# A change to a kernel

A Trainium2 kernel in Tile. Each change is traced through the code before it is run; then its result is given, and at the end why.

## The inputs

From the reference program:

~~~python
kernel_name = 'mk_xattn_ffn_d1_seqx_r4_f78b94'
~~~

The reference program's inputs, by name, type and shape:

~~~text
x: float32 [4, 512, 256]
ctx_1024: float32 [4, 1024, 256]
mask_BxS2_ik0: int32 [4, 1024]
L0_xattn_w_q: float32 [256, 256]
L0_xattn_w_k: float32 [256, 256]
L0_xattn_w_v: float32 [256, 256]
L0_xattn_w_o: float32 [256, 256]
L0_ffn_ln1_weight: float32 [256]
L0_ffn_ln1_bias: float32 [256]
L0_ffn_ln2_weight: float32 [256]
L0_ffn_ln2_bias: float32 [256]
L0_ffn_qkv_weight: float32 [384, 256]
L0_ffn_proj_weight: float32 [256, 256]
L0_ffn_router_weight: float32 [8, 256]
L0_ffn_moe_w1: float32 [8, 256, 512]
L0_ffn_moe_w2: float32 [8, 512, 256]
~~~

## The kernel

This version passes the check below. Parts that the changes do not touch are left out, as marked.

~~~python
from contextlib import ExitStack
import concourse.bass as bass
import concourse.tile as tile
from concourse import mybir
from concourse._compat import with_exitstack
F32 = mybir.dt.float32
I32 = mybir.dt.int32
AF = mybir.ActivationFunctionType
ALU = mybir.AluOpType
AX = mybir.AxisListType
PSUM = bass.MemoryType.PSUM
P = 128
B, S, SK, D = 4, 512, 1024, 256
H, DK, KVH, REP = 16, 16, 4, 4
E, F = 8, 512
NQT = S // P
NKC = SK // P
NC = H // 4
KC = D // P
EPS = 1e-5
# ... lines 21 to 26 stand in the diff
C_DEN = C_ID + P
C_SPREAD = C_DEN + NC * H
C_KROWS = C_SPREAD + NC * P
C_QROW = C_KROWS + P
C_MAXROW = C_QROW + P
C_RANK = C_MAXROW + P
C_END = C_RANK + E
def _step(gens):
    for g in list(gens):
        if next(g, StopIteration) is StopIteration:
            gens.remove(g)
def _finish(gens):
    while gens:
        _step(gens)
@with_exitstack
def kernel_body(
    ctx: ExitStack,
    tc: tile.TileContext,
    x: bass.AP,
    ctxT: bass.AP,
    mask: bass.AP,
    wq: bass.AP,
    wk: bass.AP,
    wv: bass.AP,
    wo: bass.AP,
    ln1_w: bass.AP,
    ln1_b: bass.AP,
    ln2_w: bass.AP,
    ln2_b: bass.AP,
    qkv_w: bass.AP,
    proj_w: bass.AP,
    router_w: bass.AP,
    moe_w1: bass.AP,
    moe_w2: bass.AP,
    consts: bass.AP,
    out: bass.AP,
):
    nc = tc.nc
    cpool = ctx.enter_context(tc.tile_pool(name="cpool", bufs=1))
# ... lines 66 to 76 stand in the diff
    xt = cpool.tile([P, B, NQT, D], F32, name="xt")
    def layer_norm(pool, dst, src, n, tag):
        st = pool.tile([P, n, 6], F32, tag=f"st{tag}", name=f"st{tag}")
        mv = pool.tile([P, n, 2], F32, tag=f"mv{tag}", name=f"mv{tag}")
        rs = pool.tile([P, n], F32, tag=f"rs{tag}", name=f"rs{tag}")
        for i in range(n):
            nc.vector.bn_stats(st[:, i, :], src(i))
            nc.vector.bn_aggr(mv[:, i, :], st[:, i, :])
        nc.scalar.activation(rs, mv[:, :, 1], AF.Sqrt, bias=eps)
        nc.vector.reciprocal(rs, rs)
        for i in range(n):
            nc.vector.tensor_scalar(
                dst(i), src(i), mv[:, i, 0:1], rs[:, i : i + 1], ALU.subtract, ALU.mult
            )
    with ExitStack() as actx:
        wpool = actx.enter_context(tc.tile_pool(name="aw", bufs=1))
# ... lines 93 to 328 stand in the diff
    ps1 = ctx.enter_context(tc.tile_pool(name="fps1", bufs=2, space=PSUM))
    psu = ctx.enter_context(tc.tile_pool(name="fpsu", bufs=2, space=PSUM))
    psd = ctx.enter_context(tc.tile_pool(name="fpsd", bufs=2, space=PSUM))
    qkv_sb = wpool.tile([P, KC, 384], F32, name="qkv_sb")
    proj_sb = wpool.tile([P, KC, D], F32, name="proj_sb")
    router_sb = wpool.tile([P, KC, E], F32, name="router_sb")
    ln_sb = wpool.tile([P, 4, KC], F32, name="ln_sb")
    nc.sync.dma_start(out=qkv_sb, in_=qkv_w.rearrange("(c p) m -> p c m", p=P))
    for i, v in enumerate((ln1_w, ln1_b, ln2_w, ln2_b)):
        nc.scalar.dma_start(out=ln_sb[:, i, :], in_=v.rearrange("(c p) -> p c", p=P))
    nc.sync.dma_start(out=proj_sb, in_=proj_w.rearrange("(c p) m -> p c m", p=P))
    nc.scalar.dma_start(out=router_sb, in_=router_w.rearrange("(c p) m -> p c m", p=P))
    w1_sb, w2_sb = [], []
    for e in range(E):
        w1e = wpool.tile([P, KC, F], F32, name=f"w1_{e}")
        nc.sync.dma_start(out=w1e, in_=moe_w1[e].rearrange("(c p) f -> p c f", p=P))
        w2e = wpool.tile([P, F // P, D], F32, name=f"w2_{e}")
        nc.sync.dma_start(out=w2e, in_=moe_w2[e].rearrange("(c p) d -> p c d", p=P))
        w1_sb.append(w1e)
        w2_sb.append(w2e)
    xT, gates, acc = {}, {}, {}
    def transposed(dst, src, name, weight=None):
        for c in range(KC):
            ps = ps1.tile([P, 512], F32, tag="ps1", name=f"{name}_{c}")
            for b in range(B):
                nc.tensor.transpose(
                    ps[:, b * P : (b + 1) * P], src[:, b, c * P : (c + 1) * P], ident
                )
            if weight is None:
                nc.scalar.copy(dst[:, c, :], ps)
            else:
                nc.vector.tensor_scalar(
                    dst[:, c, :],
                    ps,
                    ln_sb[:, weight, c : c + 1],
                    ln_sb[:, weight + 1, c : c + 1],
                    ALU.mult,
                    ALU.add,
                )
    def before_experts(t):
        hid = p2.tile([P, B, D], F32, tag="hid", name=f"hid{t}")
        layer_norm(p2, lambda b: hid[:, b, :], lambda b: xt[:, b, t, :], B, "f")
        yield
        hn = p1.tile([P, B, D], F32, tag="hn", name=f"hn{t}")
        layer_norm(p2, lambda b: hn[:, b, :], lambda b: hid[:, b, :], B, "f")
        yield
        hT = p1.tile([P, KC, B * P], F32, tag="hT", name=f"hT{t}")
        transposed(hT, hn, f"psh{t}", 0)
        yield
        qkv = p2.tile([P, B, 384], F32, tag="qkv", name=f"qkv{t}")
        for b in range(B):
            ps = ps1.tile([P, 512], F32, tag="ps1", name=f"psq{t}_{b}")
            for c in range(KC):
                nc.tensor.matmul(
                    ps[:, :384],
                    hT[:, c, b * P : (b + 1) * P],
                    qkv_sb[:, c, :],
                    start=(c == 0),
                    stop=(c == KC - 1),
                )
            nc.scalar.copy(qkv[:, b, :], ps[:, :384])
        yield
        sc = p2.tile([P, B, B, H], F32, tag="sc", name=f"sc{t}")
        for i in range(B - 1):
            nc.gpsimd.memset(sc[:, i, i + 1 :, :], LOWEST)
        for i in range(B):
            pr = p2.tile([P, B, H, DK], F32, tag="pr", name=f"pr{t}_{i}")
            for j in range(i + 1):
                nc.gpsimd.tensor_tensor(
                    pr[:, j].rearrange("p (k r) d -> p k r d", r=REP),
                    qkv[:, i, 0:D].rearrange("p (k r d) -> p k r d", r=REP, d=DK),
                    qkv[:, j, D : D + KVH * DK]
                    .rearrange("p (k d) -> p k d", d=DK)
                    .unsqueeze(2)
                    .to_broadcast([P, KVH, REP, DK]),
                    ALU.mult,
                )
            nc.vector.tensor_reduce(sc[:, i, 0 : i + 1, :], pr[:, 0 : i + 1], AX.X, ALU.add)
            yield
        mx = p2.tile([P, B, H], F32, tag="fmx", name=f"fmx{t}")
        nc.vector.tensor_reduce(mx, sc.rearrange("p i j h -> p i h j"), AX.X, ALU.max)
        nc.vector.tensor_tensor(
            sc, sc, mx.unsqueeze(2).to_broadcast([P, B, B, H]), ALU.subtract
        )
        nc.scalar.activation(sc, sc, AF.Exp, scale=SCALE)
        sm = p2.tile([P, B, H], F32, tag="fsm", name=f"fsm{t}")
        nc.vector.tensor_reduce(sm, sc.rearrange("p i j h -> p i h j"), AX.X, ALU.add)
        nc.vector.reciprocal(sm, sm)
        nc.vector.tensor_tensor(
            sc, sc, sm.unsqueeze(2).to_broadcast([P, B, B, H]), ALU.mult
        )
        yield
        at = p1.tile([P, B, D], F32, tag="at", name=f"at{t}")
        for i in range(B):
            pr = p2.tile([P, B, H, DK], F32, tag="pr", name=f"pv{t}_{i}")
            for j in range(i + 1):
                nc.gpsimd.tensor_tensor(
# ... lines 426 to 428 left out
                    .unsqueeze(3)
                    .to_broadcast([P, KVH, REP, DK]),
                    qkv[:, j, D + KVH * DK :]
                    .rearrange("p (k d) -> p k d", d=DK)
                    .unsqueeze(2)
                    .to_broadcast([P, KVH, REP, DK]),
                    ALU.mult,
                )
            nc.vector.tensor_reduce(
                at[:, i, :],
                pr[:, 0 : i + 1].rearrange("p j h d -> p (h d) j"),
                AX.X,
                ALU.add,
            )
            yield
        aT = p1.tile([P, KC, B * P], F32, tag="aT", name=f"aT{t}")
        transposed(aT, at, f"psa{t}")
        yield
        for b in range(B):
            ps = ps1.tile([P, 512], F32, tag="ps1", name=f"psp{t}_{b}")
            for c in range(KC):
                nc.tensor.matmul(
                    ps[:, :D],
# ... lines 452 to 454 left out
                    stop=(c == KC - 1),
                )
            nc.vector.tensor_tensor(hid[:, b, :], ps[:, :D], hid[:, b, :], ALU.add)
        yield
        acc[t] = p2.tile([P, B, D], F32, tag="acc", name=f"acc{t}")
        nc.gpsimd.tensor_tensor(acc[t], xt[:, :, t, :], hid, ALU.add)
        hn = p1.tile([P, B, D], F32, tag="hn", name=f"hm{t}")
        layer_norm(p2, lambda b: hn[:, b, :], lambda b: hid[:, b, :], B, "f")
        yield
        xT[t] = p2.tile([P, KC, B * P], F32, tag="xT", name=f"xT{t}")
        transposed(xT[t], hn, f"psx{t}", 2)
        yield
        lg = p2.tile([P, B, E], F32, tag="lg", name=f"lg{t}")
        ps = ps1.tile([P, 512], F32, tag="ps1", name=f"psl{t}")
        for b in range(B):
            for c in range(KC):
                nc.tensor.matmul(
# ... lines 472 to 475 left out
                    stop=(c == KC - 1),
                )
        nc.vector.tensor_copy(lg.rearrange("p b e -> p (b e)"), ps[:, : B * E])
        one = [P, B, 1]
        full = [P, B, E]
        m = p2.tile(one, F32, tag="m", name=f"m{t}")
        nc.vector.tensor_reduce(m, lg, AX.X, ALU.max)
        nc.vector.tensor_tensor(lg, lg, m.to_broadcast(full), ALU.subtract)
        nc.scalar.activation(lg, lg, AF.Exp)
        nc.vector.tensor_reduce(m, lg, AX.X, ALU.add)
        nc.vector.reciprocal(m, m)
        nc.vector.tensor_tensor(lg, lg, m.to_broadcast(full), ALU.mult)
        yield
        left = p2.tile(full, F32, tag="left", name=f"left{t}")
        cand = p2.tile(full, F32, tag="cand", name=f"cand{t}")
        ranks = rank.unsqueeze(1).to_broadcast(full)
        def largest(dst, src):
            nc.vector.tensor_reduce(m, src, AX.X, ALU.max)
            nc.vector.tensor_tensor(cand, src, m.to_broadcast(full), ALU.is_equal)
            nc.vector.tensor_tensor(cand, cand, ranks, ALU.mult)
            nc.vector.tensor_reduce(m, cand, AX.X, ALU.max)
            nc.vector.tensor_tensor(dst, cand, m.to_broadcast(full), ALU.is_equal)
        first = p2.tile(full, F32, tag="first", name=f"first{t}")
        second = p2.tile(full, F32, tag="second", name=f"second{t}")
        largest(first, lg)
        nc.vector.scalar_tensor_tensor(left, first, -2.0, lg, ALU.mult, ALU.add)
        largest(second, left)
        nc.vector.tensor_tensor(first, first, second, ALU.add)
        gates[t] = p2.tile(full, F32, tag="gates", name=f"gates{t}")
        nc.vector.tensor_tensor(gates[t], lg, first, ALU.mult)
    def experts(t, behind):
        def down(e, hm):
            for b in range(B):
                ps = psd.tile([P, D], F32, tag="psd", name=f"psd{t}_{e}_{b}")
# ... lines 510 to 517 left out
                nc.vector.scalar_tensor_tensor(
# ... lines 519 to 522 left out
                    ALU.mult,
                    ALU.add,
                )
        last = None
        for e in range(E):
            hm = p2.tile([P, F // P, B * P], F32, tag="hm", name=f"hm{t}_{e}")
            for fp in range(F // P // 2):
                ps = psu.tile([P, 2, 512], F32, tag="psu", name=f"psu{t}_{e}_{fp}")
                for i in range(2):
                    f = 2 * fp + i
                    for c in range(KC):
                        nc.tensor.matmul(
# ... lines 535 to 538 left out
                            stop=(c == KC - 1),
                        )
                nc.scalar.activation(hm[:, 2 * fp : 2 * fp + 2, :], ps, AF.Gelu_apprx_tanh)
                _step(behind)
            if last is not None:
                down(*last)
            last = (e, hm)
            _step(behind)
        down(*last)
# ... lines 548 to 550 left out
    behind = [before_experts(0)]
    _finish(behind)
    for t in range(NQT):
        if t + 1 < NQT:
            behind.append(before_experts(t + 1))
        experts(t, behind)
        _finish(behind)
def _constants():
    import numpy as np
    c = np.zeros((P, C_END), np.float32)
    inv_freq = (1.0 / 10000.0 ** (np.arange(0, DK, 2, dtype=np.float32) / np.float32(DK))).astype(np.float32)
    angles = np.arange(SK, dtype=np.float32)[:, None] * inv_freq[None, :]
    cos, sin = np.cos(angles).T, np.sin(angles).T
    c[:, C_ID : C_ID + P] = np.eye(P, dtype=np.float32)
    c[:, C_RANK : C_RANK + E] = np.arange(E, 0, -1)
    for j in range(4):
        for d in range(DK):
            a, r = 32 * j + d, 32 * j + DK + d
            c[a, C_ROPE : C_ROPE + SK] = cos[d // 2]
            c[r, C_ROPE : C_ROPE + SK] = sin[d // 2] if d % 2 else -sin[d // 2]
            c[a, C_FOLD + a] = c[r, C_FOLD + a] = 1.0
            for g in range(NC):
                c[4 * g + j, C_SPREAD + g * P + a] = 1.0
        for g in range(NC):
            c[32 * j + DK, C_DEN + g * H + 4 * g + j] = 1.0
        one, mask = 32 * j + DK, 32 * j + DK + 1
        c[0, C_KROWS + mask] = c[1, C_KROWS + one] = 1.0
        c[0, C_QROW + mask] = 1.0
        c[j, C_MAXROW + one] = 1.0
    return c
def _paired(w):
    import numpy as np
    v = w.reshape(NC, 4, DK // 2, 2, D)
    return np.ascontiguousarray(
        np.stack([v, v[:, :, :, ::-1]], 2).reshape(NC, P, D).transpose(2, 0, 1)
    )
def _laid_out(inputs):
    import numpy as np
    a = {k: np.asarray(v) for k, v in inputs.items()}
    wo = np.zeros((NC, 4, 2 * DK, D), np.float32)
    wo[:, :, :DK] = a["L0_xattn_w_o"].T.reshape(NC, 4, DK, D)
    return {
        "x": a["x"],
        "ctxT": a["ctx_1024"].transpose(0, 2, 1),
        "mask": a["mask_BxS2_ik0"],
        "wq": _paired(a["L0_xattn_w_q"]),
        "wk": _paired(a["L0_xattn_w_k"]),
        "wv": a["L0_xattn_w_v"].T,
        "wo": wo.reshape(NC, P, D),
# ... lines 600 to 603 left out
        "qkv_w": a["L0_ffn_qkv_weight"].T,
        "proj_w": a["L0_ffn_proj_weight"].T,
        "router_w": a["L0_ffn_router_weight"].T,
# ... lines 607 to 610 left out
def kernel(**inputs):
    import concourse.bacc as bacc
    import numpy as np
    from concourse.bass_utils import run_bass_kernel_spmd
    nc = bacc.Bacc("TRN2", target_bir_lowering=False, num_devices=1)
    arrays, args = {}, []
    for name, a in _laid_out(inputs).items():
        a = np.ascontiguousarray(a)
        arrays[f"in_{name}_dram"] = a
        args.append(
            nc.dram_tensor(
                f"in_{name}_dram", a.shape, mybir.dt.from_np(a.dtype), kind="ExternalInput"
            ).ap()
        )
    args.append(nc.dram_tensor("out_0_dram", (B, S, D), F32, kind="ExternalOutput").ap())
    with tile.TileContext(nc) as tc:
        kernel_body(tc, *args)
    r = run_bass_kernel_spmd(nc, [arrays], core_ids=[0])
    return r.results[0]["out_0_dram"]
~~~

## The check

Each version is built for the chip and then run in the instruction-level simulator with its race detector on. The run must end, and the outputs must be finite and agree with the reference within bounds. A version can fail by a data race, a semaphore race, a deadlock, NaN or inf, wrong values, a read of memory that it has not written, or a refusal by the build. The simulator fills memory that was never written with NaN and refuses most reads of bytes that still belong to an earlier tile. Tile gives a tile its slot at its first write; tiles of one tag take their slots in the order in which the code first writes them, while other ready work may be reordered; a deadlock over slots is found when the kernel is built.

## Change 1, to the kernel above

~~~diff
--- before.py
+++ after.py
@@ -21,6 +21,13 @@
 SCALE = 0.25
 MASKED = -40000.0
 LOWEST = -3.0e38
+AHEAD = 10
+COMPUTE = {
+    mybir.EngineType.PE,
+    mybir.EngineType.Activation,
+    mybir.EngineType.DVE,
+    mybir.EngineType.Pool,
+}
 C_ROPE = 0
 C_FOLD = C_ROPE + SK
 C_ID = C_FOLD + P
@@ -66,11 +73,7 @@
     cst = cpool.tile([P, C_END], F32, name="cst")
     nc.sync.dma_start(out=cst, in_=consts)
     rope = cst[:, C_ROPE : C_ROPE + SK]
-    fold = cst[:, C_FOLD : C_FOLD + P]
     ident = cst[:, C_ID : C_ID + P]
-    krows = cst[0:2, C_KROWS : C_KROWS + P]
-    qrow = cst[0:1, C_QROW : C_QROW + P]
-    maxrow = cst[0:4, C_MAXROW : C_MAXROW + P]
     rank = cst[:, C_RANK : C_RANK + E]
     eps = cpool.tile([P, 1], F32, name="eps")
     nc.gpsimd.memset(eps, EPS)
@@ -93,236 +96,345 @@
         p1 = actx.enter_context(tc.tile_pool(name="a1", bufs=1))
         p2 = actx.enter_context(tc.tile_pool(name="a2", bufs=2))
         p3 = actx.enter_context(tc.tile_pool(name="a3", bufs=3))
-        ps1 = actx.enter_context(tc.tile_pool(name="aps1", bufs=3, space=PSUM))
-        pss = actx.enter_context(tc.tile_pool(name="apss", bufs=2, space=PSUM))
+        psw = actx.enter_context(tc.tile_pool(name="apsw", bufs=4, space=PSUM))
+        pss = actx.enter_context(tc.tile_pool(name="apss", bufs=3, space=PSUM))
         pso = actx.enter_context(tc.tile_pool(name="apso", bufs=1, space=PSUM))
-        ctx_sb, mask_sb = {}, {}
-        def load_batch(b):
-            ctx_sb[b] = p2.tile([P, KC, SK], F32, tag="ctx", name=f"ctx{b}")
-            nc.sync.dma_start(
-                out=ctx_sb[b], in_=ctxT[b].rearrange("(c p) s -> p c s", p=P)
-            )
-            mask_sb[b] = p1.tile([P, SK], I32, tag="mask", name=f"mask{b}")
-            nc.scalar.dma_start(out=mask_sb[b], in_=mask[b].partition_broadcast(P))
-        wk_sb = wpool.tile([P, KC, NC, P], F32, name="wk_sb")
-        wq_sb = wpool.tile([P, KC, NC, P], F32, name="wq_sb")
-        wv_sb = wpool.tile([P, KC, D], F32, name="wv_sb")
-        wo_sb = wpool.tile([P, NC, D], F32, name="wo_sb")
-        load_batch(0)
-        nc.scalar.dma_start(out=wk_sb, in_=wk.rearrange("(c p) g m -> p c g m", p=P))
-        nc.scalar.dma_start(out=wv_sb, in_=wv.rearrange("(c p) m -> p c m", p=P))
+        actx.enter_context(tc.manual_schedule(engines=COMPUTE))
+        def work(name):
+            return psw.tile([P, 512], F32, tag="w", name=name)
+        ctx_sb = {}
+        def load_ctx(b):
+            ctx_sb[b] = p1.tile([P, KC, SK], F32, tag="ctx", name=f"ctx{b}")
+            for h in range(2):
+                cols = slice(h * 512, (h + 1) * 512)
+                nc.sync.dma_start(
+                    out=ctx_sb[b][:, :, cols],
+                    in_=ctxT[b].rearrange("(c p) s -> p c s", p=P)[:, :, cols],
+                )
+        wkp_sb = wpool.tile([P, KC, NC, P], F32, name="wkp_sb")
+        wqp_sb = wpool.tile([P, KC, NC, P], F32, name="wqp_sb")
+        wkv_sb = wpool.tile([P, KC, 2 * D], F32, name="wkv_sb")
+        wo_sb = wpool.tile([P, KC, D], F32, name="wo_sb")
+        mask_sb = wpool.tile([B * NKC, P], I32, name="mask_sb")
+        nc.scalar.dma_start(out=wkp_sb, in_=wk.rearrange("(c p) g m -> p c g m", p=P))
+        nc.scalar.dma_start(
+            out=wkv_sb[:, :, D : 2 * D], in_=wv.rearrange("(c p) m -> p c m", p=P)
+        )
+        nc.scalar.dma_start(out=mask_sb, in_=mask.rearrange("b (k p) -> (b k) p", p=P))
+        nc.scalar.dma_start(out=wqp_sb, in_=wq.rearrange("(c p) g m -> p c g m", p=P))
+        load_ctx(0)
         for b in range(B):
             nc.sync.dma_start(out=xt[:, b], in_=x[b].rearrange("(t p) d -> p t d", p=P))
-        nc.scalar.dma_start(out=wq_sb, in_=wq.rearrange("(c p) g m -> p c g m", p=P))
-        nc.scalar.dma_start(out=wo_sb, in_=wo.rearrange("g p m -> p g m"))
-        ones = wpool.tile([1, S], F32, name="ones")
-        nc.gpsimd.memset(ones, 1.0)
-        xnT, vaug, roped, bias = {}, {}, {}, {}
-        k1, q2, o_raw = {}, {}, {}
-        def prepare_batch(b):
-            if b + 1 < B:
-                load_batch(b + 1)
-            roped[b] = p2.tile([P, SK], F32, tag="roped", name=f"roped{b}")
-            nc.vector.scalar_tensor_tensor(
-                roped[b], mask_sb[b], 0.0, rope, ALU.not_equal, ALU.mult
-            )
-            bias[b] = p2.tile([2, SK], F32, tag="bias", name=f"bias{b}")
-            nc.gpsimd.memset(bias[b], 1.0)
-            nc.vector.tensor_scalar(
-                bias[b][0:1, :], mask_sb[b][0:1, :], 0.0, MASKED, ALU.is_equal, ALU.mult
-            )
-            yield
-            vaug[b] = []
-            for kc in range(NKC):
-                va = p2.tile([P, H, 2 * DK], F32, tag="vaug", name=f"va{b}_{kc}", bufs=12)
-                nc.gpsimd.memset(va, 1.0)
-                ps = ps1.tile([P, 512], F32, tag="ps1", name=f"psv{b}_{kc}")
+        for h in range(H):
+            c, r = divmod(DK * h, P)
+            g, j = divmod(h, 4)
+            nc.sync.dma_start(
+                out=wo_sb[r : r + DK, c, :], in_=wo[g, 32 * j : 32 * j + DK, :]
+            )
+        for c in range(KC):
+            nc.gpsimd.tensor_copy(
+                wkv_sb[:, c, 0:D].rearrange("p (h d) -> p h d", d=DK),
+                wkp_sb[:, c].rearrange("p g (j s d) -> p (g j) s d", s=2, d=DK)[:, :, 0, :],
+            )
+        kaug = wpool.tile([P, 2, NKC, H, 2 * DK], F32, name="kaug")
+        vaug = wpool.tile([P, 2, NKC, H, 2 * DK], F32, name="vaug")
+        qaug = wpool.tile([P, 2, NQT, H, 2 * DK], F32, name="qaug")
+        for s in range(2):
+            nc.gpsimd.memset(kaug[:, s, :, :, DK:], 0.0)
+            nc.gpsimd.memset(kaug[:, s, :, :, DK : DK + 1], 1.0)
+            nc.gpsimd.memset(qaug[:, s, :, :, DK:], 0.0)
+            nc.gpsimd.memset(qaug[:, s, :, :, DK + 1 : DK + 2], 1.0)
+            nc.gpsimd.memset(vaug[:, s, :, :, DK:], 1.0)
+        fac = wpool.tile([P, NKC, 2 * DK], F32, name="fac")
+        ps = work("psfac")
+        for h in range(2):
+            for i in range(4):
+                kc = 4 * h + i
+                nc.tensor.transpose(
+                    ps[:, i * P : (i + 1) * P], rope[:, kc * P : (kc + 1) * P], ident
+                )
+            nc.vector.tensor_copy(
+                fac[:, 4 * h : 4 * h + 4, :],
+                ps.rearrange("p (i m) -> p i m", m=P)[:, :, 0 : 2 * DK],
+            )
+            ps = work("psfac2") if h == 0 else ps
+        keep = wpool.tile([B * NKC, P], F32, name="keep")
+        nc.vector.tensor_scalar(keep, mask_sb, 0.0, None, ALU.not_equal)
+        ps = work("psmask")
+        nc.tensor.transpose(ps[:, 0 : B * NKC], keep, ident[0 : B * NKC, 0 : B * NKC])
+        kept = wpool.tile([P, B * NKC], F32, name="kept")
+        nc.vector.tensor_copy(kept, ps[:, 0 : B * NKC])
+        lost = wpool.tile([P, B * NKC], F32, name="lost")
+        nc.vector.tensor_scalar(lost, kept, 0.0, MASKED, ALU.is_equal, ALU.mult)
+        st = wpool.tile([P, B * NQT, 6], F32, name="st")
+        mv = wpool.tile([P, B * NQT, 2], F32, name="mv")
+        rs = wpool.tile([P, B * NQT], F32, name="rs")
+        def statistics(b):
+            for i in range(b * NQT, (b + 1) * NQT):
+                nc.vector.bn_stats(st[:, i, :], xt[:, b, i % NQT, :])
+                nc.vector.bn_aggr(mv[:, i, :], st[:, i, :])
+        def roots(b0, b1):
+            r = rs[:, b0 * NQT : b1 * NQT]
+            nc.scalar.activation(r, mv[:, b0 * NQT : b1 * NQT, 1], AF.Sqrt, bias=eps)
+            nc.vector.reciprocal(r, r)
+        def rotate(engine, dst, src, f, name):
+            a = p2.tile([P, H, DK], F32, tag="ra", name=f"ra{name}")
+            r = p2.tile([P, H, DK], F32, tag="rb", name=f"rb{name}")
+            def over(x):
+                return x.unsqueeze(1).to_broadcast([P, H, x.shape[-1]])
+            engine.tensor_tensor(a, src, over(f[:, 0:DK]), ALU.mult)
+            for i in range(2):
+                engine.tensor_tensor(
+                    r[:, :, i::2],
+                    src[:, :, 1 - i :: 2],
+                    over(f[:, DK + i : 2 * DK : 2]),
+                    ALU.mult,
+                )
+            engine.tensor_tensor(dst, a, r, ALU.add)
+        kfac, xnT, on, onT = {}, {}, {}, {}
+        def mask_batch(b):
+            kfac[b] = p2.tile([P, NKC, 2 * DK], F32, tag="kfac", name=f"kfac{b}")
+            keys = slice(b * NKC, (b + 1) * NKC)
+            nc.gpsimd.tensor_tensor(
+                kfac[b],
+                fac,
+                kept[:, keys].unsqueeze(2).to_broadcast([P, NKC, 2 * DK]),
+                ALU.mult,
+            )
+            nc.gpsimd.tensor_copy(
+                kaug[:, b % 2, :, :, DK + 1],
+                lost[:, keys].unsqueeze(2).to_broadcast([P, NKC, H]),
+            )
+        def project_kv(b, kc):
+            if kc == 0:
+                mask_batch(b)
+            ps = work(f"pskv{b}_{kc}")
+            for c in range(KC):
+                nc.tensor.matmul(
+                    ps,
+                    ctx_sb[b][:, c, kc * P : (kc + 1) * P],
+                    wkv_sb[:, c, :],
+                    start=(c == 0),
+                    stop=(c == KC - 1),
+                )
+            ks = p2.tile([P, H, DK], F32, tag="ks", name=f"ks{b}_{kc}")
+            nc.scalar.copy(ks, ps[:, 0:D].rearrange("p (h d) -> p h d", d=DK))
+            nc.scalar.copy(
+                vaug[:, b % 2, kc, :, 0:DK], ps[:, D:].rearrange("p (h d) -> p h d", d=DK)
+            )
+            engine = nc.vector if b == 0 and kc % 3 else nc.gpsimd
+            rotate(engine, kaug[:, b % 2, kc, :, 0:DK], ks, kfac[b][:, kc, :], f"k{b}_{kc}")
+            if kc == NKC - 1 and b + 1 < B:
+                load_ctx(b + 1)
+        def normalize_x(b):
+            xn = p1.tile([P, NQT, D], F32, tag="xn", name=f"xn{b}")
+            for t in range(NQT):
+                i = b * NQT + t
+                nc.gpsimd.tensor_scalar(
+                    xn[:, t, :],
+                    xt[:, b, t, :],
+                    mv[:, i, 0:1],
+                    rs[:, i : i + 1],
+                    ALU.subtract,
+                    ALU.mult,
+                )
+            xnT[b] = p1.tile([P, KC, S], F32, tag="xnT", name=f"xnT{b}")
+            return xn
+        xn_of = {}
+        def transpose_x(b, c):
+            if c == 0:
+                xn_of[b] = normalize_x(b)
+            ps = work(f"psx{b}_{c}")
+            for t in range(NQT):
+                nc.tensor.transpose(
+                    ps[:, t * P : (t + 1) * P], xn_of[b][:, t, c * P : (c + 1) * P], ident
+                )
+            nc.scalar.copy(xnT[b][:, c, :], ps)
+        def project_q(b, half):
+            if half == 0:
+                nc.gpsimd.memset(qaug[:, b % 2, :, :, DK : DK + 1], 0.0)
+            ps = work(f"psq{b}_{half}")
+            for i in range(2):
+                t = 2 * half + i
                 for c in range(KC):
                     nc.tensor.matmul(
-                        ps[:, :D],
-                        ctx_sb[b][:, c, kc * P : (kc + 1) * P],
-                        wv_sb[:, c, :],
+                        ps[:, i * D : (i + 1) * D],
+                        xnT[b][:, c, t * P : (t + 1) * P],
+                        wqp_sb[:, c].rearrange("p g (j s d) -> p (g j) s d", s=2, d=DK)[:, :, 0, :],
                         start=(c == 0),
                         stop=(c == KC - 1),
                     )
-                nc.scalar.copy(
-                    va[:, :, 0:DK], ps[:, :D].rearrange("p (h d) -> p h d", d=DK)
-                )
-                vaug[b].append(va)
-                yield
-            xn = p1.tile([P, NQT, D], F32, tag="xn", name=f"xn{b}")
-            layer_norm(p2, lambda t: xn[:, t, :], lambda t: xt[:, b, t, :], NQT, "x")
-            xnT[b] = p2.tile([P, KC, S], F32, tag="xnT", name=f"xnT{b}")
-            yield
-            for c in range(KC):
-                ps = ps1.tile([P, 512], F32, tag="ps1", name=f"psx{b}_{c}")
-                for t in range(NQT):
-                    nc.tensor.transpose(
-                        ps[:, t * P : (t + 1) * P], xn[:, t, c * P : (c + 1) * P], ident
-                    )
-                nc.scalar.copy(xnT[b][:, c, :], ps)
-                yield
-        def prepare_heads(b, g):
+            qs = p1.tile([P, 2, H, DK], F32, tag="qs", name=f"qs{b}_{half}")
+            nc.scalar.copy(
+                qs.rearrange("p i h d -> p (i h d)"), ps
+            )
+            for i in range(2):
+                t = 2 * half + i
+                engine = nc.vector if b == 0 and i else nc.gpsimd
+                rotate(engine, qaug[:, b % 2, t, :, 0:DK], qs[:, i], fac[:, t, :], f"q{b}_{t}")
+        kT, q1, q2, mx, av, oraw = {}, {}, {}, {}, {}, {}
+        def columns(aug, b, i, g):
+            return aug[:, b % 2, i, 4 * g : 4 * g + 4, :].rearrange("p j d -> p (j d)")
+        def transpose_k(m, h):
+            b, g = divmod(m, NC)
+            if h == 0:
+                kT[m] = p3.tile([P, SK], F32, tag="kT", name=f"kT{m}")
+            ps = work(f"psk{m}_{h}")
+            for i in range(4):
+                nc.tensor.transpose(
+                    ps[:, i * P : (i + 1) * P], columns(kaug, b, 4 * h + i, g), ident
+                )
+            nc.scalar.copy(kT[m][:, h * 512 : (h + 1) * 512], ps)
+        def transpose_q(m, with_maximum):
+            b, g = divmod(m, NC)
+            name = f"q{1 + with_maximum}_{m}"
+            q = p2.tile([P, S], F32, tag=f"q{1 + with_maximum}", name=name)
+            ps = work(f"ps{name}")
+            for t in range(NQT):
+                nc.tensor.transpose(
+                    ps[:, t * P : (t + 1) * P], columns(qaug, b, t, g), ident
+                )
+            if with_maximum:
+                nc.vector.tensor_copy(q, ps)
+            else:
+                nc.scalar.copy(q, ps)
+            (q2 if with_maximum else q1)[m] = q
+        def maximum(m, c, j):
+            t, h = divmod(c, 2)
+            if c == 0 and m not in mx:
+                mx[m] = p2.tile([P, NQT, 4, 2], F32, tag="mx", name=f"mx{m}")
+            rows = slice(32 * j, 32 * j + 32)
+            ps = work(f"psm{m}_{c}_{j}")
+            nc.tensor.matmul(
+                ps,
+                q1[m][rows, t * P : (t + 1) * P],
+                kT[m][rows, h * 512 : (h + 1) * 512],
+                start=True,
+                stop=True,
+            )
+            nc.vector.tensor_reduce(mx[m][:, t, j, h : h + 1], ps, AX.X, ALU.max)
+        def maxima_done(m):
+            b, g = divmod(m, NC)
+            nc.vector.tensor_reduce(
+                qaug[:, b % 2, :, 4 * g : 4 * g + 4, DK], mx[m], AX.X, ALU.max, negate=True
+            )
+        ex = {}
+        def numerators(m, kc, j):
+            rows = slice(32 * j, 32 * j + 32)
+            ps = pss.tile([P, 512], F32, tag="s", name=f"pss{m}_{kc}_{j}")
+            nc.tensor.matmul(
+                ps,
+                kT[m][rows, kc * P : (kc + 1) * P],
+                q2[m][rows, :],
+                start=True,
+                stop=True,
+            )
+            ex[m, kc, j] = p2.tile([P, S], F32, tag="ex", name=f"ex{m}_{kc}_{j}", bufs=10)
+            nc.scalar.activation(ex[m, kc, j], ps, AF.Exp, scale=SCALE)
+        def products(m, kc):
+            b, g = divmod(m, NC)
+            if kc == 0:
+                av[m] = pso.tile([P, S], F32, tag="av", name=f"av{m}")
+            for j in range(4):
+                nc.tensor.matmul(
+                    av[m][32 * j : 32 * j + 32, :],
+                    vaug[:, b % 2, kc, 4 * g + j, :],
+                    ex.pop((m, kc, j)),
+                    start=(kc == 0),
+                    stop=(kc == NKC - 1),
+                )
+            if kc == NKC - 1:
+                oraw[m] = p2.tile([P, S], F32, tag="oraw", name=f"oraw{m}")
+                nc.scalar.copy(oraw[m], av[m])
+        def divide(m):
+            b, g = divmod(m, NC)
             if g == 0:
-                yield from prepare_batch(b)
-            k = p2.tile([P, SK], F32, tag="k1", name=f"k{b}_{g}")
-            for h in range(2):
-                cols = slice(h * 512, (h + 1) * 512)
-                ps = ps1.tile([P, 512], F32, tag="ps1", name=f"psk{b}_{g}_{h}")
+                on[b] = p2.tile([P, NQT, D], F32, tag="on", name=f"on{b}")
+            ps = work(f"psd{m}")
+            for t in range(NQT):
+                nc.tensor.transpose(
+                    ps[:, t * P : (t + 1) * P], oraw[m][:, t * P : (t + 1) * P], ident
+                )
+            o = ps.rearrange("p (t j d) -> p t j d", t=NQT, d=2 * DK)
+            rec = p2.tile([P, NQT, 4], F32, tag="rec", name=f"rec{m}")
+            nc.vector.reciprocal(rec, o[:, :, :, DK])
+            nc.vector.tensor_tensor(
+                on[b][:, :, 4 * g * DK : 4 * (g + 1) * DK].rearrange(
+                    "p t (j d) -> p t j d", d=DK
+                ),
+                o[:, :, :, 0:DK],
+                rec.unsqueeze(3).to_broadcast([P, NQT, 4, DK]),
+                ALU.mult,
+            )
+        def transpose_o(b, c):
+            if c == 0:
+                onT[b] = p1.tile([P, KC, S], F32, tag="onT", name=f"onT{b}")
+            ps = work(f"pso{b}_{c}")
+            for t in range(NQT):
+                nc.tensor.transpose(
+                    ps[:, t * P : (t + 1) * P], on[b][:, t, c * P : (c + 1) * P], ident
+                )
+            nc.scalar.copy(onT[b][:, c, :], ps)
+        def project_o(b, half):
+            ps = work(f"psp{b}_{half}")
+            for i in range(2):
+                t = 2 * half + i
                 for c in range(KC):
                     nc.tensor.matmul(
-                        ps,
-                        wk_sb[:, c, g, :],
-                        ctx_sb[b][:, c, cols],
+                        ps[:, i * D : (i + 1) * D],
+                        onT[b][:, c, t * P : (t + 1) * P],
+                        wo_sb[:, c, :],
                         start=(c == 0),
                         stop=(c == KC - 1),
                     )
-                sk = p2.tile([P, 512], F32, tag="sk", name=f"sk{b}_{g}_{h}")
-                nc.vector.tensor_tensor(sk, ps, roped[b][:, cols], ALU.mult)
-                yield
-                ps = ps1.tile([P, 512], F32, tag="ps1", name=f"psf{b}_{g}_{h}")
-                nc.tensor.matmul(ps, fold, sk, start=True, stop=False)
-                nc.tensor.matmul(ps, krows, bias[b][:, cols], start=False, stop=True)
-                nc.scalar.copy(k[:, cols], ps)
-                yield
-            ps = ps1.tile([P, 512], F32, tag="ps1", name=f"psq{b}_{g}")
-            for c in range(KC):
-                nc.tensor.matmul(
-                    ps,
-                    wq_sb[:, c, g, :],
-                    xnT[b][:, c, :],
-                    start=(c == 0),
-                    stop=(c == KC - 1),
-                )
-            sq = p2.tile([P, 512], F32, tag="sk", name=f"sq{b}_{g}")
-            nc.vector.tensor_tensor(sq, ps, rope[:, :S], ALU.mult)
-            yield
-            ps = ps1.tile([P, 512], F32, tag="ps1", name=f"psg{b}_{g}")
-            nc.tensor.matmul(ps, fold, sq, start=True, stop=False)
-            nc.tensor.matmul(ps, qrow, ones, start=False, stop=True)
-            q = p2.tile([P, S], F32, tag="q1", name=f"q{b}_{g}")
-            nc.scalar.copy(q, ps)
-            yield
-            mx = p2.tile([P, NQT, 4, 2], F32, tag="mx", name=f"mx{b}_{g}")
-            for t in range(NQT):
-                for h in range(2):
-                    for j in range(4):
-                        rows = slice(32 * j, 32 * j + 32)
-                        ps = ps1.tile([P, 512], F32, tag="ps1", name=f"psm{b}_{g}_{t}_{h}_{j}")
-                        nc.tensor.matmul(
-                            ps,
-                            q[rows, t * P : (t + 1) * P],
-                            k[rows, h * 512 : (h + 1) * 512],
-                            start=True,
-                            stop=True,
-                        )
-                        nc.vector.tensor_reduce(
-                            mx[:, t, j, h : h + 1], ps, AX.X, ALU.max
-                        )
-                        if j % 2:
-                            yield
-            nm = p2.tile([P, NQT, 4], F32, tag="nm", name=f"nm{b}_{g}")
-            nc.vector.tensor_reduce(nm, mx, AX.X, ALU.max, negate=True)
-            ps = ps1.tile([P, 512], F32, tag="ps1", name=f"psn{b}_{g}")
-            for t in range(NQT):
-                nc.tensor.matmul(
-                    ps[0:4, t * P : (t + 1) * P], nm[:, t, :], ident, start=True, stop=True
-                )
-            nmT = p2.tile([4, S], F32, tag="nmT", name=f"nmT{b}_{g}")
-            nc.vector.tensor_copy(nmT, ps[0:4, :])
-            yield
-            ps = ps1.tile([P, 512], F32, tag="ps1", name=f"psr{b}_{g}")
-            nc.tensor.matmul(ps, maxrow, nmT, start=True, stop=True)
-            qm = p2.tile([P, S], F32, tag="q2", name=f"qm{b}_{g}")
-            nc.vector.tensor_tensor(qm, ps, q, ALU.add)
-            k1[b, g], q2[b, g] = k, qm
-        def finish_batch(b):
-            ps = ps1.tile([P, 512], F32, tag="ps1", name=f"psd{b}")
-            for g in range(NC):
-                nc.tensor.matmul(
-                    ps[0:H, :],
-                    cst[:, C_DEN + g * H : C_DEN + (g + 1) * H],
-                    o_raw[b, g],
-                    start=(g == 0),
-                    stop=(g == NC - 1),
-                )
-            rec = p1.tile([H, S], F32, tag="rec", name=f"rec{b}")
-            nc.vector.reciprocal(rec, ps[0:H, :])
-            yield
-            oT = []
-            for g in range(NC):
-                ps = ps1.tile([P, 512], F32, tag="ps1", name=f"pse{b}_{g}")
-                nc.tensor.matmul(
-                    ps,
-                    cst[0:H, C_SPREAD + g * P : C_SPREAD + (g + 1) * P],
-                    rec,
-                    start=True,
-                    stop=True,
-                )
-                o = p2.tile([P, S], F32, tag="oT", name=f"oT{b}_{g}", bufs=4)
-                nc.vector.tensor_tensor(o, ps, o_raw[b, g], ALU.mult)
-                oT.append(o)
-                yield
-            for t in range(NQT):
-                ps = ps1.tile([P, 512], F32, tag="ps1", name=f"psp{b}_{t}")
-                for g in range(NC):
-                    nc.tensor.matmul(
-                        ps[:, :D],
-                        oT[g][:, t * P : (t + 1) * P],
-                        wo_sb[:, g, :],
-                        start=(g == 0),
-                        stop=(g == NC - 1),
-                    )
-                nc.vector.tensor_tensor(xt[:, b, t, :], ps[:, :D], xt[:, b, t, :], ALU.add)
-                yield
-        def attend(b, g, behind):
-            k, q = k1[b, g], q2[b, g]
-            av = pso.tile([P, S], F32, tag="av", name=f"av{b}_{g}")
-            def products(kc, jp, ex):
-                for i in range(2):
-                    j = 2 * jp + i
-                    nc.tensor.matmul(
-                        av[32 * j : 32 * j + 32, :],
-                        vaug[b][kc][:, 4 * g + j, :],
-                        ex[:, i, :],
-                        start=(kc == 0),
-                        stop=(kc == NKC - 1),
-                    )
-            last = None
-            for kc in range(NKC):
-                for jp in range(2):
-                    ps = pss.tile([P, 2, 512], F32, tag="pss", name=f"pss{b}_{g}_{kc}_{jp}")
-                    for i in range(2):
-                        rows = slice(32 * (2 * jp + i), 32 * (2 * jp + i) + 32)
-                        nc.tensor.matmul(
-                            ps[:, i, :],
-                            k[rows, kc * P : (kc + 1) * P],
-                            q[rows, :],
-                            start=True,
-                            stop=True,
-                        )
-                    ex = p3.tile([P, 2, S], F32, tag="ex", name=f"ex{b}_{g}_{kc}_{jp}")
-                    nc.scalar.activation(ex, ps, AF.Exp, scale=SCALE)
-                    if last is not None:
-                        products(*last)
-                    last = (kc, jp, ex)
-                    _step(behind)
-                    if kc % 2:
-                        _step(behind)
-            products(*last)
-            o_raw[b, g] = p2.tile([P, S], F32, tag="oraw", name=f"oraw{b}_{g}", bufs=5)
-            nc.scalar.copy(o_raw[b, g], av)
-        units = [(b, g) for b in range(B) for g in range(NC)]
-        behind = [prepare_heads(*units[0])]
-        _finish(behind)
-        for n, (b, g) in enumerate(units):
-            if n + 1 < len(units):
-                behind.append(prepare_heads(*units[n + 1]))
-            attend(b, g, behind)
-            _finish(behind)
-            if g == NC - 1:
-                behind.append(finish_batch(b))
-        _finish(behind)
+            rows = xt[:, b, 2 * half : 2 * half + 2, :].rearrange("p t d -> p (t d)")
+            nc.vector.tensor_tensor(rows, ps, rows, ALU.add)
+        M = B * NC
+        tasks = {}
+        def at(step, f, *args):
+            tasks.setdefault(step, []).append((f, args))
+        for m in range(M):
+            at(8 * m - AHEAD - 4, transpose_k, m, 0)
+            at(8 * m - AHEAD - 3, transpose_k, m, 1)
+            at(8 * m - AHEAD - 2, transpose_q, m, False)
+            at(8 * m - 2, transpose_q, m, True)
+            at(8 * m + 9, divide, m)
+        for b in range(B):
+            slots = [T for T in range(32 * b - 46, 32 * b - 14) if T % 8 in (0, 5, 7)]
+            parts = [(transpose_x, b, c) for c in range(KC)]
+            parts += [(project_kv, b, kc) for kc in range(NKC)]
+            parts += [(project_q, b, half) for half in range(2)]
+            for T, part in zip(slots, parts):
+                at(T, *part)
+            at(32 * b + 42, transpose_o, b, 0)
+            at(32 * b + 43, transpose_o, b, 1)
+            at(32 * b + 44, project_o, b, 0)
+            at(32 * b + 46, project_o, b, 1)
+        statistics(0)
+        roots(0, 1)
+        early = []
+        for T in sorted(T for T in tasks if T < -AHEAD):
+            early += tasks.pop(T)
+        early.sort(key=lambda task: task[0] is not project_kv)
+        for f, args in early:
+            f(*args)
+        for b in range(1, B):
+            statistics(b)
+        roots(1, B)
+        for T in range(-AHEAD, max(tasks) + 1):
+            n, kc = divmod(T, 8)
+            m, c = divmod(T + AHEAD, 8)
+            for a, j in ((0, 1), (2, 3), (1, 0), (3, 2)):
+                if m < M:
+                    maximum(m, c, a)
+                if 0 <= n < M:
+                    numerators(n, kc, j)
+            if m < M and c == 7:
+                maxima_done(m)
+            if 0 <= T - 1 < 8 * M:
+                products(*divmod(T - 1, 8))
+            for f, args in tasks.pop(T, ()):
+                f(*args)
     wpool = ctx.enter_context(tc.tile_pool(name="fw", bufs=1))
     p1 = ctx.enter_context(tc.tile_pool(name="f1", bufs=1))
     p2 = ctx.enter_context(tc.tile_pool(name="f2", bufs=2))
~~~

### Trace

1. Hunks in order.
   - Constants: `AHEAD = 10` and the engine set `COMPUTE` appear.
   - Setup: the names `fold`, `krows`, `qrow` and `maxrow` go.
   - Attention pools: PSUM becomes `apsw` 4, `apss` 3, `apso` 1, and `manual_schedule` covers the four compute engines.
   - Loads: context per batch with tag `ctx` at one buffer, `mask_sb` as [32, 128], `wkv_sb` assembled from `wkp_sb`, `wo_sb` in 16-row pieces.
   - Resident tiles: `kaug`, `vaug`, `qaug` with two batch halves chosen by `b % 2`; `fac`, `kept`, `lost`; `st`, `mv`, `rs` with one column per (batch, tile).
   - Bodies: `project_kv`, `normalize_x`, `transpose_x`, `project_q`, `transpose_k`, `transpose_q`, `maximum`, `numerators`, `products`, `divide`, `transpose_o`, `project_o`.
   - Driver: a table `tasks` keyed by step, an early list, then the loop from `-AHEAD`.

2. PSUM. Each `work`, `pss` and `av` tile is [P, 512] fp32, 2048 bytes, one bank: 4 + 3 + 1 = 8 banks. The Trainium skill's PSUM page gives 8 banks, so it fits exactly.

3. SBUF, in bytes per partition.
   - `wpool`: 3 × 4096 + 2048 + 512 + 32768 + 32768 + 16384 + 1024 + 512 + 128 + 128 + 384 + 128 + 64 = 99136.
   - `p1`: 8192 + 4096 + 4096 + 2048 + 4096 = 22528.
   - `p2`: `ra`, `rb`, `ks` 6144; `kfac` 2048; `q1`, `q2` 8192; `mx` 256; `ex` 20480; `oraw` 4096; `on` 8192; `rec` 128; sum 49536.
   - `p3`: 12288. `cpool`: `cst` 2248 × 4 = 8992, `xt` 16384, `eps` padded to 32, sum 25408.
   - Total 208896. The skill's SBUF page gives about 208 KiB usable, so about 3,900 bytes remain before small padding.

4. Operand legality. Do Pool instructions touch PSUM? `rotate` reads `ks` or `qs`, which ScalarE copied to SBUF, plus `kfac` or `fac`. `normalize_x` reads `xt`, `mv`, `rs`; `mask_batch` reads `fac`, `kept`, `lost`. All lie in SBUF. Row-tiled matmuls in `maximum` take both operands at partitions 32j, and each gets its own bank. `products` writes four disjoint quadrants of the `av` bank with `start=(kc == 0)` each, so no clear crosses quadrants.

5. Buffer lifetimes. `kT[m]` is born at step 8m-14 and last read by `numerators` at 8m+7: 22 steps against three slots of 8 steps each, so it fits. `ex`: four tiles per step, consumed one step later, so about eight live against ten. `q1` lives from 8m-12 to 8m-3 with two slots. These close.

6. The slot table. For b = 0 the range is -46 to -15 and residues 0, 5, 7 give -43, -41, -40, -35, -33, -32, -27, -25, -24, -19, -17, -16. That is 12 slots for 2 + 8 + 2 = 12 parts. For b = 1 the range is -14 to 17: since -11 mod 8 = 5, the slots are -11, -9, -8, -3, -1, 0, 5, 7, 8, 13, 15, 16. Hence `(transpose_x, 1, 0)` sits at step -11. For b = 2 the slots begin 21, 23, 24, 29.

7. Which steps are early? `for T in sorted(T for T in tasks if T < -AHEAD)` takes T < -10. That includes all of batch 0's parts, `transpose_k(0, ·)` at -14 and -13, `transpose_q(0, False)` at -12, and also -11, which holds `transpose_x(1, 0)`. The sort puts `project_kv` first and is stable, so `transpose_x(1, 0)` is issued last in the early list.

8. Who has written what `transpose_x(1, 0)` reads? With `c == 0` it calls `normalize_x(1)`, which for t = 0..3 uses i = 4..7 and reads `mv[:, i, 0:1]` and `rs[:, i : i + 1]`. Before the early loop only `statistics(0)` and `roots(0, 1)` run; they write columns 0..3. `statistics(1)` and `roots(1, B)` stand after `for f, args in early`. Could the dependency tracker order the later writes first? It follows code order, so the later DVE writes become writes after a read and wait for Pool. Could another tile have left finite bytes there? `mv` and `rs` are fresh in `wpool`, and no printed line clears them. Columns 4..7 are therefore read before any write.

9. Consequence: the four Pool `tensor_scalar` calls of `normalize_x(1)` take NaN-filled scalars, and `xn1`, `xnT[1]`, `qaug` of batch 1 and the batch's outputs follow. It does not depend on the schedule, since the order is fixed by code.

10. A second place, the half reuse of `vaug`. `project_kv(2, 0)` runs at step 24 and overwrites `vaug[:, 0, 0]`. `products(*divmod(T - 1, 8))` at T = 25 is `products(3, 0)`, batch 0, reading `vaug[:, 0, 0, 12..15]`. Batch 0's last group would thus use batch 2's values for key chunk 0. For kc = 1 the overwrite is at 29 and the read at 26, which is safe. So one chunk gives finite wrong values, later than the finding of step 8.

11. Other halves. `kaug` half 0: `mask_batch(2)` is at 24 and batch 0's last `transpose_k(3, 1)` at 24 - 13 = 11, so that closes. `qaug` half 0: batch 2's `project_q` is at 47 and 48, long after `transpose_q(3, True)` at 22.

12. Weighing. The read of `mv` and `rs` columns 4..7 is certain and comes before the main loop starts; the `vaug` overwrite is certain too but comes later. Space, banks and slot order close. The forecast is a failure at `normalize_x(1)`, by reading statistics that no instruction has written; the NaN fill is the form in which those bytes arrive, so a NaN report is the nearest alternative.

Verdict before the run: it reads memory that it has not written, or goes out of bounds (chance of passing: 3 in 100).

### Result

The version read memory that it had not written, or went out of bounds.

~~~text
RuntimeError: Attempt to read data for sbuf tensor mv_155 (id: 23) accessed memory that's uninitialized
~~~

## Trying a fix

Step 8 found it: `mv_155` is `mv`, whose columns 4 to 7 the early `transpose_x(1, 0)` reads. Batch 1's statistics and roots must precede the early list. Step 10's `vaug` slip is mended too: residue 1 puts `project_kv(2, 0)` at 25, behind `products(3, 0)`.

~~~diff
--- before.py
+++ after.py
@@ -401,5 +401,5 @@
             at(8 * m + 9, divide, m)
         for b in range(B):
-            slots = [T for T in range(32 * b - 46, 32 * b - 14) if T % 8 in (0, 5, 7)]
+            slots = [T for T in range(32 * b - 46, 32 * b - 14) if T % 8 in (1, 5, 7)]
             parts = [(transpose_x, b, c) for c in range(KC)]
             parts += [(project_kv, b, kc) for kc in range(NKC)]
@@ -413,4 +413,6 @@
         statistics(0)
         roots(0, 1)
+        statistics(1)
+        roots(1, 2)
         early = []
         for T in sorted(T for T in tasks if T < -AHEAD):
@@ -419,7 +421,7 @@
         for f, args in early:
             f(*args)
-        for b in range(1, B):
+        for b in range(2, B):
             statistics(b)
-        roots(1, B)
+        roots(2, B)
         for T in range(-AHEAD, max(tasks) + 1):
             n, kc = divmod(T, 8)
~~~

Columns 4 to 7 are written before the early list, and batches 2 and 3 still get theirs before steps 21 and 53. Each batch keeps 12 slots; its last, 32b - 15, stands before `transpose_k` at 32b - 14. At steps 25 and 57 the products are issued before the tasks, so the `vaug` writes wait for them. No tile is added. The remaining risk is a hidden fault in values or in the manual order; the other lifetimes close when recounted. Chance of passing: 86 in 100.

The patched version passed the check.

The run confirms that the patched version builds and agrees with the reference; it was not run on a chip. The `mv` order is cured. The residue hunk was tested by no run alone, so the `vaug` fault rests on code order. "must precede the early list" is too strong: moving step -11's task into the main loop would also do.

## Why change 1 failed

The rule is that bytes must be written before they are read, and it comes from the check and the code. Before the change `layer_norm` computed each batch's statistics just before it used them, so no split of a task list could part the two. A chip would be harmed by the code order alone, since the Pool scalars would hold whatever lay in those columns; no chip run shows it.

The trace in hindsight. The forecast was right. Steps 6 to 8 decided it. Step 9 is false in "take NaN-filled scalars": the simulator refused the read itself, so no later value was formed. Step 12 repeats the error in "the NaN fill is the form in which those bytes arrive". The result settles step 8's doubt over leftover bytes. Step 10's second fault is real in the failing code by its order, but that run did not reach it. Step 10 names half 0 only: `project_kv(3, 0)` at step 56 likewise overwrites half 1 before `products(7, 0)` reads it at step 57. The patched version lacks both, because the overwrites move to steps 25 and 57, where `products` is called before the `tasks.pop(T, ())` loop. The totals in step 3 recount correctly.

To carry over. When a software-pipelined task table is split by a step threshold into an early list and a main loop, list every task that falls below the threshold, those of later batches included, and check that its inputs are written before that task is called, either ahead of the early list or by a task that stands earlier in it.
